# A change to a kernel

A Trainium2 kernel in raw Bass for eight cores. Each change is traced through the code before it is run; then its result is given, and at the end why.

## The inputs

The reference program's inputs, by name, type and shape, before any split over the cores:

~~~text
x: float32 [8, 256, 128]
ctx_1024: float32 [8, 256, 128]
g_xattn: float32 [4]
g_ffn: float32 [4]
L0_xattn_igate_kernel: float32 [384, 4]
L0_xattn_igate_bias: float32 [4]
L0_xattn_fgate_kernel: float32 [384, 4]
L0_xattn_fgate_bias: float32 [4]
L0_xattn_rms_scale: float32 [32]
L0_ffn_router_w: float32 [128, 8]
L0_ffn_w1: float32 [8, 128, 512]
L0_ffn_b1: float32 [8, 512]
L0_ffn_w2: float32 [8, 512, 128]
L0_ffn_b2: float32 [8, 128]
L0_ffn_gamma: float32 [8, 128]
L0_ffn_beta: float32 [8, 128]
L1_xattn_Wq: float32 [128, 128]
L1_xattn_Wk: float32 [128, 128]
L1_xattn_Wv: float32 [128, 128]
L1_ffn_router_w: float32 [32, 128]
L1_ffn_router_bias: float32 [32]
L1_ffn_gate_w: float32 [32, 128, 128]
L1_ffn_up_w: float32 [32, 128, 128]
L1_ffn_down_w: float32 [32, 128, 128]
L1_ffn_sgate_w: float32 [512, 128]
L1_ffn_sup_w: float32 [512, 128]
L1_ffn_sdown_w: float32 [128, 512]
L2_xattn_Wq: float32 [128, 128]
L2_xattn_Wkv: float32 [16, 128]
L2_xattn_Wc: float32 [128, 128]
L2_ffn_q_w: float32 [128, 128]
L2_ffn_q_b: float32 [128]
L2_ffn_k_w: float32 [128, 64]
L2_ffn_k_b: float32 [64]
L2_ffn_v_w: float32 [128, 64]
L2_ffn_v_b: float32 [64]
L2_ffn_o_w: float32 [128, 128]
L2_ffn_o_b: float32 [128]
L2_ffn_router_w: float32 [128, 8]
L2_ffn_router_b: float32 [8]
L2_ffn_w1: float32 [8, 128, 256]
L2_ffn_b1: float32 [8, 256]
L2_ffn_w2: float32 [8, 256, 128]
L2_ffn_b2: float32 [8, 128]
L3_xattn_Wq: float32 [128, 128]
L3_xattn_bq: float32 [128]
L3_xattn_Wk: float32 [128, 128]
L3_xattn_bk: float32 [128]
L3_xattn_Wv: float32 [128, 128]
L3_xattn_bv: float32 [128]
L3_ffn_gate_w: float32 [8, 128]
L3_ffn_lb_bias: float32 [8]
L3_ffn_w1: float32 [8, 128, 128]
L3_ffn_w2: float32 [8, 128, 128]
L3_ffn_cfc: float32 [128, 128]
L3_ffn_cproj: float32 [128, 128]
~~~

## The kernel

This version passes the check below. Parts that the changes do not touch are left out, as marked.

~~~python
from contextlib import ExitStack
import numpy as np
import concourse.bass as bass
from concourse import mybir
F32 = mybir.dt.float32
F16 = mybir.dt.float16
BF16 = mybir.dt.bfloat16
U32 = mybir.dt.uint32
ALU = mybir.AluOpType
ACT = mybir.ActivationFunctionType
X_AXIS = mybir.AxisListType.X
CORES = 8
P = 128
N, D = 256, 128
T = N // P
NHEAD = 16
BLK = 32
HG = P // BLK
GROUPS = NHEAD // HG
# ... lines 20 to 22 left out
SHIFT = 1024.0
W_SCALE = 64.0
# ... lines 25 to 30 left out
class Steps:
    def __init__(self, sem):
        self.sem, self.n = sem, 0
    def inc(self, ins):
        ins.then_inc(self.sem, 1)
        self.n += 1
    def link(self, eng, ins):
        ins.then_inc(self.sem, 1)
        self.n += 1
        eng.wait_ge(self.sem, self.n)
# ... lines 41 to 43 left out
    st = k.dve_steps
# ... lines 45 to 62 left out
def warm_up(nc, k, products, bank=5):
# ... lines 64 to 85 left out
class Loads:
# ... lines 87 to 91 left out
        self.s_hi, self.s_lo = k.sem("piece_hi"), k.sem("piece_lo")
        self.pieces = []
# ... lines 94 to 98 left out
    def whole(self, nc, sp, name, dst, src):
# ... lines 100 to 105 left out
    def make_hi(self, nc, act, p, part=0, parts=1, scale=True):
        _, _, n, at = self.pieces[p]
        if part == 0:
            act.wait_ge(self.s_piece[p % RING], 16 * (p // RING + 1))
        a, b = n * part // parts, n * (part + 1) // parts
        piece = self.k.ring[:, p % RING, a:b]
        ins = nc.scalar.activation(self.k.w_hi[:, at + a:at + b], piece, ACT.Copy, scale=W_SCALE)
        if scale:
            ins = nc.scalar.activation(piece, piece, ACT.Copy, scale=W_SCALE)
        if part == parts - 1:
            ins.then_inc(self.s_hi, 1)
    def make_lo(self, nc, pool, p, part=0, parts=1):
        _, _, n, at = self.pieces[p]
        if part == 0:
            pool.wait_ge(self.s_hi, p + 1)
        a, b = n * part // parts, n * (part + 1) // parts
        ins = nc.gpsimd.tensor_tensor(self.k.w_lo[:, at + a:at + b], self.k.ring[:, p % RING, a:b], self.k.w_hi[:, at + a:at + b],
                                      ALU.subtract)
        if part == parts - 1:
            ins.then_inc(self.s_lo, 1)
    def scale_lo(self, nc, dve, p):
        _, _, n, at = self.pieces[p]
# ... lines 128 to 162 left out
def mlstm(nc, k, prep):
    NH, HD = 4, 32
# ... lines 165 to 182 left out
    s_ctp, s_ctx, s_wkv, s_mask, s_g, s_a, s_abs, s_soft, s_top, s_em, s_ntop, s_tp, s_cols, s_v, s_st, s_lg, s_d, s_c, s_o, s_n, s_sq, s_ss, s_rs = [
        k.sem("l0x_" + n) for n in ("ctx_tp", "ctxT", "kv_gates", "mask", "gates", "a", "abs_f", "softplus", "m", "exp_m", "neg_top",
# ... lines 185 to 190 left out
    def tensor(pe):
# ... lines 192 to 204 left out
        nc.tensor.matmul(gates, wg[:, 0, :], k.xnT[:, :], start=False, stop=True).then_inc(s_g, 1)
        def scores(r):
# ... lines 207 to 209 left out
            nc.tensor.matmul(st[:, N:W3], k.ctxT[hs, P:N], k.xnT[hs, P:N], start=True, stop=True).then_inc(s_st, 1)
        def mask(r):
            nc.tensor.matmul(lg_bank(r)[:, 0:W3], k.identb[:, :], k.cmask[:, :], start=True, stop=False, skip_group_check=True)
        def log_decay(r):
# ... lines 214 to 216 left out
            nc.tensor.matmul(lg[:, N:W3], sel, rows[:, P:N], start=False, stop=True, skip_group_check=True).then_inc(s_lg, 1)
        def weigh(r):
            pe.wait_ge(s_c, r + 1)
            c = cT[r % 2]
            nc.tensor.matmul(out[:, 0, r, :], c[:, 0:P], Vm[:, 0, r, :], start=True, stop=True)
            nc.tensor.matmul(out[:, 1, r, :], c[:, P:N], Vm[:, 0, r, :], start=True, stop=False)
            nc.tensor.matmul(out[:, 1, r, :], c[:, N:W3], Vm[:, 1, r, :], start=False, stop=True).then_inc(s_o, 1)
        def turn(i, src):
            for t in range(T):
                at = NH * (2 * i + t)
                ins = nc.tensor.transpose(cols_psum[:, at:at + NH], src[:, t * P:(t + 1) * P], k.ident[0:NH, 0:NH])
            ins.then_inc(s_tp, 1)
# ... lines 229 to 252 left out
    def scalar(act):
        st = k.act_steps
# ... lines 255 to 258 left out
        nc.scalar.activation(k.ctxT[:, :], k.ps[:, 5, 0:N], ACT.Copy).then_inc(s_ctx, 1)
# ... lines 260 to 263 left out
        nc.scalar.activation(soft, e1, ACT.Ln, bias=1.0).then_inc(s_soft, 1)
        nc.scalar.preload_act_table_set("exp_and_others")
        nc.scalar.activation(k.tanh_g[:, :], k.g_all, ACT.Tanh).then_inc(k.s_tanh, 1)
        L.make_hi(nc, act, 0, scale=False)
        act.wait_ge(s_top, 1)
        nc.scalar.activation(em, m_, ACT.Exp, scale=-1.0).then_inc(s_em, 1)
        L.make_hi(nc, act, 1, scale=False)
        act.wait_ge(s_cols, 1)
        for r in range(NH):
# ... lines 273 to 277 left out
            nc.scalar.activation(dT[r % 2][:, N:W3], lg[:, N:W3], ACT.Exp, bias=aT[:, 1, r:r + 1]).then_inc(s_d, 1)
        nc.scalar.preload_act_table_set("sqrt_and_others")
        L.make_hi(nc, act, 2, scale=False)
        act.wait_ge(s_n, 1)
        nc.scalar.activation(squares, out[:, :, :, 0:HD], ACT.Square).then_inc(s_sq, 1)
        L.make_hi(nc, act, 3, 0, 2, scale=False)
        act.wait_ge(s_ss, 1)
        nc.scalar.activation(ss, ss, ACT.Sqrt).then_inc(s_rs, 1)
        L.make_hi(nc, act, 3, 1, 2, scale=False)
# ... lines 287 to 292 left out
    def vector(dve):
        st = k.dve_steps
# ... lines 295 to 300 left out
        nc.vector.tensor_copy(k.identh[:, :], k.ident).then_inc(k.s_identh, 1)
# ... lines 302 to 307 left out
        nc.vector.scalar_tensor_tensor(e1, f_min, -1.0, f_min, ALU.mult, ALU.min).then_inc(s_abs, 1)
# ... lines 309 to 312 left out
        nc.vector.scalar_tensor_tensor(a_, k.ps[i_row, 6, 0:N], k.gate_b[i_row, 0:1], cs, ALU.add, ALU.subtract).then_inc(s_a, 1)
# ... lines 314 to 317 left out
        nc.vector.tensor_scalar(ntop, top, -1.0, None, ALU.mult).then_inc(s_ntop, 1)
# ... lines 319 to 324 left out
        for r in range(NH):
# ... lines 326 to 329 left out
            nc.vector.scalar_tensor_tensor(cT[r % 2], k.ps[:, r, 0:W3], SCALE, dT[r % 2], ALU.mult, ALU.mult).then_inc(s_c, 1)
        L.scale_lo(nc, dve, 1)
        dve.wait_ge(s_o, NH)
        summed = out[:, :, :, 0:HD]
        at = k.attn[:, :, :].rearrange("p t (h e) -> p t h e", h=NH)
# ... lines 335 to 351 left out
class Feed:
    def __init__(self, nc, k, tag, ln, E, K, kind, router, bias=None, guard=None):
        self.nc, self.k, self.tag, self.ln, self.E, self.K, self.kind = nc, k, tag, ln, E, K, kind
        self.router, self.bias, self.guard = router, bias, guard
        self.s_xh, self.s_xl, self.s_logits, self.s_arg, self.s_exp, self.s_G = k.feed_sems
        self.at = ("l0f", "l1f", "l2f", "l3f").index(tag) + 1
# ... lines 358 to 369 left out
    def turned_scalar(self, act):
        nc, k = self.nc, self.k
        for t in range(T):
            act.wait_ge(k.ln_tp, T * self.ln + t + 1)
            nc.scalar.activation(k.xh[:, t * P:(t + 1) * P], turned(k, self.ln, t), ACT.Copy).then_inc(self.s_xh, 1)
            nc.scalar.activation(k.xnT[:, t * P:(t + 1) * P], turned(k, self.ln, t), ACT.Copy).then_inc(k.ln_T, 1)
        nc.scalar.preload_act_table_set("gelu_and_others" if self.kind == "softmax_top" else "exp_and_others")
    def inputs_vector(self, dve):
        k = self.k
        for t in range(T):
            dve.wait_ge(k.ln_T, T * self.ln + t + 1)
            cols = slice(t * P, (t + 1) * P)
            self.nc.vector.tensor_tensor(k.xl[:, cols], k.xnT[:, cols], k.xh[:, cols], ALU.subtract).then_inc(self.s_xl, 1)
# ... lines 383 to 388 left out
    def exp_scalar(self, act):
# ... lines 390 to 392 left out
        elif self.kind == "sigmoid":
            self.nc.scalar.activation(self.ex, self.raw, ACT.Exp, scale=-1.0).then_inc(self.s_exp, 1)
# ... lines 395 to 398 left out
    def pick_vector(self, dve):
        nc, st, E, K = self.nc, self.k.dve_steps, self.E, self.K
# ... lines 401 to 411 left out
        if self.kind == "softmax_top":
            nc.vector.tensor_tensor(self.one, self.top[:, :, 0], self.top[:, :, 1], ALU.subtract)
            st.link(dve, nc.vector.tensor_tensor(self.ex, logits, self.top[:, :, 0:1].to_broadcast([P, T, E]), ALU.subtract))
            nc.vector.scalar_tensor_tensor(self.ex, self.one.unsqueeze(2).to_broadcast([P, T, E]), 0.5, self.ex,
                                           ALU.mult, ALU.add).then_inc(self.s_arg, 1)
        elif self.kind != "sigmoid":
            nc.vector.tensor_tensor(self.ex, logits, self.top[:, :, 0:1].to_broadcast([P, T, E]), ALU.subtract).then_inc(self.s_arg, 1)
# ... lines 419 to 423 left out
    def weigh_vector(self, dve, midway=None, scale=1.0):
        nc, k, st, E = self.nc, self.k, self.k.dve_steps, self.E
# ... lines 426 to 428 left out
        if self.kind == "softmax_top":
            st.link(dve, nc.vector.scalar_tensor_tensor(pm, ex, 1.0, self.mask, ALU.add, ALU.mult))
            dve.wait_ge(k.s_tanh, 1)
            nc.vector.tensor_scalar(k.G[:, :, 0:E], pm, 0.5, scale, ALU.mult, ALU.mult).then_inc(self.s_G, 1)
            dve.wait_ge(self.s_G, self.at)
# ... lines 434 to 450 left out
        nc.vector.scalar_tensor_tensor(k.G[:, :, 0:E], pm, scale, by_token, ALU.mult, ALU.mult).then_inc(self.s_G, 1)
        dve.wait_ge(self.s_G, self.at)
    def up(self, pe, out, col):
        nc, k = self.nc, self.k
        at = k.up_at[self.tag] + col
# ... lines 456 to 458 left out
def normed_experts(nc, k, ln, prep=(), packs=()):
# ... lines 460 to 471 left out
    s_up, s_act, s_xb, s_R, s_var, s_std, s_rs, s_fw, s_gtp, s_gT, s_beta = [k.sem(f"{tag}_{n}") for n in (
        "up", "hidden", "residual", "summed", "var", "var_eps", "rstd", "gated_rstd", "gates_tp", "gates_T", "beta")]
    s_dn, k.l0f_var = k.l0f_downs, s_var
    bank = lambda e, b: k.ps[:, b, 0:N]
    down = lambda e: k.ps[:, 4 + e % R, 0:N].rearrange("p (t d) -> p t d", t=T)
    def tensor(pe):
# ... lines 478 to 493 left out
        for e in range(E + 1):
# ... lines 495 to 500 left out
            if e == 2:
                pe.wait_ge(f.s_G, f.at)
# ... lines 503 to 512 left out
    def guard(act, e):
        act.wait_ge(s_var, e + 1)
        nc.scalar.activation(frs[e % 2], fmv[e % 2][:, :, 1], ACT.Identity, bias=k.norm_eps).then_inc(s_std, 1)
    def scalar(act):
# ... lines 517 to 521 left out
        for e in range(E):
            if e >= R:
                act.wait_ge(s_dn, e - R + 1)
            for b in range(NF):
                i = e * NF + b
                act.wait_ge(s_up, i + 1)
                nc.scalar.activation(H[e % R][:, b, :], k.ps[:, b, 0:N], ACT.Gelu, bias=b1[:, i:i + 1],
                                     scale=1.0 / W_SCALE).then_inc(s_act, 1)
# ... lines 530 to 533 left out
            if e == 2:
                act.wait_ge(s_gtp, 1)
                nc.scalar.activation(gT, k.ps[0:E, 6, 0:N], ACT.Copy).then_inc(s_gT, 1)
# ... lines 537 to 539 left out
        nc.scalar.activation(frs[1], fmv[1][:, :, 1], ACT.Sqrt, bias=k.norm_eps).then_inc(s_std, 1)
    def pool(pool):
# ... lines 542 to 550 left out
        for e in range(E):
            if e + 2 < E:
                residual(e + 2)
            if e < E - 1:
# ... lines 555 to 557 left out
                if e == 0:
                    pool.wait_ge(f.s_G, f.at)
                nc.gpsimd.tensor_tensor(fw[e % 2], frs[e % 2], k.G[:, :, e:e + 1].rearrange("p t e -> p (t e)"), ALU.mult).then_inc(s_fw, 1)
    def vector(dve):
        st = k.dve_steps
# ... lines 563 to 566 left out
        f.weigh_vector(dve, scale=k.tanh_g[:, 1:2])
        for p in (2, 3):
            L.scale_lo(nc, dve, p)
        def stats(e):
            dve.wait_ge(s_dn, e + 1)
            dve.wait_ge(s_xb, e + 1)
            nc.vector.tensor_tensor(Rs[e % 2], down(e), xb[e % 2], ALU.add).then_inc(s_R, 1)
# ... lines 574 to 600 left out
                st.link(dve, nc.vector.tensor_tensor(k.x[:, :, :], k.x[:, :, :], k.ps[:, 7, 0:N].rearrange("p (t d) -> p t d", t=T), ALU.add))
            if e:
                weighted(e - 1)
    return dict(tensor=tensor, scalar=scalar, gpsimd=pool, vector=vector)
# ... lines 605 to 611 stand in the diff
        self.RAW = self.LAG + 2
        self.s_up, self.s_act, self.s_raw, self.s_dn, self.s_sum, self.s_Gtp, self.s_GT, self.s_b2 = [k.sem(f"{tag}_{n}") for n in (
            "up", "act", "hidden", "down", "added", "gates_tp", "gates_T", "output_bias")]
# ... lines 615 to 619 left out
        self.scale = k.tanh_mix[:, 0:1] if kind == "gelu" else k.tanh_g[:, gi:gi + 1]
# ... lines 621 to 654 left out
    def down(self, pe, u):
        nc, k = self.nc, self.k
        if u == 0:
            pe.wait_ge(k.loads.s[self.tag + "_dn"], 16)
# ... lines 659 to 662 left out
        if u >= 2:
            pe.wait_ge(self.s_sum, u - 1)
# ... lines 665 to 677 left out
        k.loads.need(pe, self.tag, (max(b for _, bs in banks for b in bs) + 1) * P - 1)
# ... lines 679 to 683 left out
        for bank, blocks in banks:
# ... lines 685 to 687 left out
    def turn_gates(self, pe):
        nc, k, f = self.nc, self.k, self.f
        pe.wait_ge(f.s_G, f.at)
# ... lines 691 to 693 left out
    def scalar(self, act):
# ... lines 695 to 697 left out
        for s in self.steps():
            if s < U:
                bank, n = self.banks(s)[0][0], self.cols(s)
                act.wait_ge(self.s_up, per * s + 1)
                if self.kind == "gelu":
                    if s >= self.RAW:
                        act.wait_ge(self.s_dn, s - self.RAW + 1)
                    for i in range(2):
                        b = self.units[s][0] * 2 + i
                        nc.scalar.activation(self.raw[s % self.RAW][:, i * N:(i + 1) * N], k.ps[:, bank, i * N:(i + 1) * N],
                                             ACT.Gelu, bias=self.b1[:, b:b + 1], scale=1.0 / W_SCALE).then_inc(self.s_act, 1)
                else:
                    if s >= 2:
                        act.wait_ge(self.s_raw, s - 1)
                    nc.scalar.activation(self.sg[s % 2][:, 0:n], k.ps[:, bank, 0:n],
                                         ACT.Silu if self.kind == "swiglu" else ACT.Relu, scale=1.0 / W_SCALE).then_inc(self.s_act, 1)
            if self.b2 is not None and s == self.LAG + 1:
                act.wait_ge(self.s_Gtp, 1)
                nc.scalar.activation(k.GTf[0:8, :], k.ps[0:8, 5, 0:N], ACT.Copy).then_inc(self.s_GT, 1)
            for p in [p for at, p in self.make if at == s]:
                k.loads.make_hi(nc, act, p)
# ... lines 719 to 727 stand in the diff
        nc, k, n = self.nc, self.k, self.cols(u)
        dve.wait_ge(self.s_act, u + 1)
        dve.wait_ge(self.s_up, len(self.banks(0)) * (u + 1))
        if u >= self.RAW:
            dve.wait_ge(self.s_dn, u - self.RAW + 1)
        nc.vector.scalar_tensor_tensor(self.raw[u % self.RAW][:, 0:n], k.ps[:, self.banks(u)[-1][0], 0:n], 1.0 / W_SCALE,
                                       self.sg[u % 2][:, 0:n], ALU.mult, ALU.mult).then_inc(self.s_raw, 1)
    def add(self, dve, u):
        nc, k, st = self.nc, self.k, self.k.dve_steps
        dve.wait_ge(self.s_dn, u + 1)
        last = u == len(self.units) - 1
        for n, blocks in enumerate(self.sums(u)):
            g = blocks[0][0] // 2 if self.kind == "gelu" else blocks[0][0] - len(self.shared_experts())
            for t in range(T):
# ... lines 742 to 744 left out
                if last and n == len(self.sums(u)) - 1 and self.done is not None:
                    ins.then_inc(self.done, 1)
# ... lines 747 to 749 left out
            elif n == len(self.sums(u)) - 1:
                ins.then_inc(self.s_sum, 1)
                dve.wait_ge(self.s_sum, u + 1)
# ... lines 753 to 755 left out
        nc, k, f, st, U = self.nc, self.k, self.f, self.k.dve_steps, len(self.units)
# ... lines 757 to 797 left out
        ins = nc.scalar.activation(a.V[:, t, :, 0:a.dv], values_psum(k, a, bank, t), ACT.Copy)
    return ins
class ContextKeys:
    def __init__(self, nc, k, a, part, bank, place=None):
        self.nc, self.k, self.a, self.part, self.bank = nc, k, a, part, bank
        self.place = part if place is None else place
        self.s_p, self.s_hi, self.s_packed = a.key_sems[:3]
        self.groups = [(g, k.ps[:, bank, c:c + N]) for g, c in ((2 * part, 0), (2 * part + 1, N))] if part < 2 else None
    def tensor(self, pe):
        nc, k, a = self.nc, self.k, self.a
        pe.wait_ge(k.loads.s[a.in_sem], 16)
# ... lines 809 to 818 left out
    def scalar(self, act):
        nc, k, a = self.nc, self.k, self.a
        act.wait_ge(self.s_p, self.place + 1)
        if self.groups:
# ... lines 823 to 826 left out
            for g, kk in self.groups:
                hi = k.hi[:, 4 + g % 2, :]
# ... lines 829 to 834 left out
        ins.then_inc(self.s_hi, 1)
    def vector(self, dve):
# ... lines 837 to 839 left out
        dve.wait_ge(self.s_hi, self.place + 1)
        if a.after is not None:
            dve.wait_ge(a.after.s_place, a.PLACED)
        for g, kk in self.groups:
            hi = k.hi[:, 4 + g % 2, :]
# ... lines 845 to 849 left out
class ContextChoice:
    def __init__(self, nc, k, a, biased, banks):
        self.nc, self.k, self.a, self.biased, self.banks = nc, k, a, biased, banks
        self.s_p, self.s_hi = k.sem("choice_projected"), k.sem("choice_hi")
        self.kv = k.ps[:, banks[1], 0:T * 16].rearrange("p (t e) -> p t e", t=T)
    def tensor(self, pe):
        nc, k, a = self.nc, self.k, self.a
        pe.wait_ge(k.loads.s[a.in_sem], 16)
# ... lines 858 to 864 left out
    def scalar(self, act):
# ... lines 866 to 870 left out
        nc.scalar.activation(k.Vc[:, :, 0, :], self.kv[:, :, 8:16], ACT.Copy).then_inc(self.s_hi, 1)
        nc.scalar.activation(k.choice[:, :], k.ps[:, self.banks[0], 0:N], ACT.Copy).then_inc(self.s_hi, 1)
    def vector(self, dve):
        nc, k = self.nc, self.k
        dve.wait_ge(self.s_hi, 1)
        nc.vector.tensor_tensor(self.spread(1), self.keys(), self.spread(0), ALU.subtract)
        nc.vector.tensor_tensor(k.Vc[:, :, 1, :], self.kv[:, :, 8:16], k.Vc[:, :, 0, :], ALU.subtract)
        for a in self.biased:
            dve.wait_ge(k.loads.s[a.in_sem], 16)
            nc.vector.tensor_scalar(a.signed[:, 0:4], a.bias[:, 0:4], a.sign_q, None, ALU.mult)
            nc.vector.tensor_scalar(a.signed[:, 4:8], a.bias[:, 4:8], a.sign_k, k.shift_rows, ALU.mult, ALU.add).then_inc(a.s_sb, 1)
class Attention:
# ... lines 883 to 893 stand in the diff
        self.b_mx = self.b_rd = NHEAD * n
        self.b_st = self.b_ex = self.UNITS * n
        if bias is not None:
            self.s_sb, self.signed = k.sem(f"{tag}_signed_bias"), k.signed[:, 8 * (n % 2):8 * (n % 2) + 8]
        if keys == "ctx":
            self.key_sems = [k.sem(f"{tag}_keys_{n}") for n in ("projected", "hi", "packed", "placed")]
            self.s_place = self.key_sems[3]
        if self.own:
            self.s_v, self.s_vc = [k.sem(f"{tag}_values{x}") for x in ("", "_copied")]
# ... lines 903 to 908 left out
        self.mx = k.small[:, 0:16].rearrange("p (r t j) -> p r t j", r=2, t=T)
# ... lines 910 to 922 left out
    def head_keys(self, g, j):
        return self.K[self.head(j), g, :] if self.own else self.k.KZ[:, 0 if self.mqa else g, j, :]
    def q_psum(self, g):
        return self.k.ps[:, (7, 5, 4, 7)[g], 0:N]
    def k_psum(self, g):
        return self.k.ps[:, (7, 5, 4, 7)[g], N:2 * N]
    def proj(self, pe, g):
        nc, k = self.nc, self.k
        if g == 3:
# ... lines 932 to 941 stand in the diff
        for t in range(T):
            out = k.ps[:, 7, t * P:t * P + nv]
            nc.tensor.matmul(out, k.xnT[:, t * P:(t + 1) * P], self.w["v"][:, 0:nv], start=True, stop=False)
            ins = nc.tensor.matmul(out, k.ones[0:1, :], self.bias_v[0:1, 0:nv], start=False, stop=True)
        ins.then_inc(self.s_v, 1)
    def max_scores(self, pe, g, js):
        nc, k = self.nc, self.k
        pe.wait_ge(self.s_prep, self.b_prep + g + 1)
        if self.keys == "ctx" and g == 0 and js[0] == 0:
            pe.wait_ge(self.s_place, self.PLACED)
        for j in js:
            if 4 * g + j >= 2:
                pe.wait_ge(self.s_rd, self.b_rd + 4 * g + j - 1)
            for t in range(T):
                ins = nc.tensor.matmul(k.ps[:, j % 2, t * N:(t + 1) * N], k.Qs[self.rows(j), g, t * P:(t + 1) * P],
                                       self.head_keys(g, j), start=True, stop=True)
            ins.then_inc(self.s_mx, 1)
    def turn(self, pe, g):
        nc, k = self.nc, self.k
        pe.wait_ge(self.s_nm, self.b_nm + g + 1)
        if g:
            pe.wait_ge(self.s_qa, self.b_qa + g)
        if g == 3:
            pe.wait_ge(self.s_ot, self.b_ot + 1)
        for t in range(T):
            ins = nc.tensor.transpose(self.MT[g][:, t * P:(t + 1) * P], k.NM[:, g % 2, t, :], k.identh[:, :])
        ins.then_inc(self.s_mt, 1)
    def scores_T(self, pe, u):
        nc, k, g, hc = self.nc, self.k, u // 2, u % 2
        if hc == 0:
            pe.wait_ge(self.s_qa, self.b_qa + g + 1)
        if g:
            pe.wait_ge(self.s_ex, self.b_ex + u - 1)
        elif hc == 1:
            pe.wait_ge(self.s_prep, self.b_prep + 3)
        for t in range(T):
            for j in (2 * hc, 2 * hc + 1):
# ... lines 979 to 996 stand in the diff
        for t in range(T):
            ins = nc.tensor.transpose(k.ps[:, 2 + t, g * P:(g + 1) * P], self.OS[g][:, t * P:(t + 1) * P], k.ident)
        if g == GROUPS - 1:
            ins.then_inc(self.s_otp, 1)
    def tensor(self, pe):
        nc, k = self.nc, self.k
        pe.wait_ge(self.k.loads.s[self.in_sem], 16)
# ... lines 1004 to 1013 left out
        self.max_scores(pe, 0, (0, 1))
        if self.keys == "ctx":
            self.proj(pe, 2)
        self.max_scores(pe, 0, (2, 3))
# ... lines 1018 to 1040 stand in the diff
        self.weigh(pe, GROUPS - 1)
        for g in (GROUPS - 2, GROUPS - 1):
            self.turn_out(pe, g)
    def proj_hi(self, act, g):
        nc, k = self.nc, self.k
# ... lines 1046 to 1052 stand in the diff
        if self.own:
            if g >= 2:
# ... lines 1055 to 1060 stand in the diff
            self.proj_hi(act, g)
        nc.scalar.preload_act_table_set("exp_and_others")
        if self.mqa:
            self.choice_scalar(act)
        if self.own:
            act.wait_ge(self.s_v, 1)
            values_copy(nc, k, self, 7).then_inc(self.s_vc, 1)
# ... lines 1068 to 1073 stand in the diff
                act.wait_ge(self.s_pv, self.b_pv + u // 2 - 1)
# ... lines 1075 to 1082 stand in the diff
                self.copy_out(act, u // 2 - 1)
        self.copy_out(act, 2)
        self.copy_out(act, 3)
        nc.scalar.preload_act_table_set("sqrt_and_others")
    def copy_out(self, act, g):
        act.wait_ge(self.s_pv, self.b_pv + g + 1)
        self.nc.scalar.activation(self.OS[g], self.OT[g], ACT.Copy).then_inc(self.s_ot, 1)
    def pack(self, dve, g):
        nc, k = self.nc, self.k
        dve.wait_ge(self.s_hi, self.b_hi + g + 1)
        if self.bias is None:
            ins = nc.vector.scalar_tensor_tensor(k.Qs[:, g, :], k.hi[:, g, :], self.sign_q, self.q_psum(g), ALU.mult, ALU.add)
        else:
            ins = nc.vector.scalar_tensor_tensor(k.Qs[:, g, :], self.q_psum(g), self.bias[:, g:g + 1], k.hi[:, g, :], ALU.add, ALU.add)
        if self.own:
            ins = nc.vector.scalar_tensor_tensor(self.K[:, g, :], self.k_psum(g), self.bias[:, 4 + g:5 + g],
                                                 k.hi[:, 4 + g % 2, :], ALU.add, ALU.add)
        if self.mqa and g == 0:
            for j in range(2, HG):
                ins = nc.vector.tensor_copy(k.KZ[self.head(j), 0, j, :], self.chosen_keys[self.head(j), :])
        ins.then_inc(self.s_prep, 1)
    def maxima(self, dve, g, js):
# ... lines 1105 to 1121 stand in the diff
        if g >= 2:
            dve.wait_ge(self.s_st, self.b_st + 2 * g - 2)
        nc.vector.tensor_tensor(k.Qaug[:, g % 2, :], self.MT[g], k.Qs[:, g, :], ALU.add).then_inc(self.s_qa, 1)
    def vector(self, dve):
        nc, k, st, dv = self.nc, self.k, self.k.dve_steps, self.dv
        if self.mqa:
            self.choice_vector(dve)
        self.pack(dve, 0)
        if self.own:
# ... lines 1131 to 1151 stand in the diff
        if self.done is not None:
            ins.then_inc(self.done, 1)
        else:
            st.link(dve, ins)
    def select_sems(self):
        k, tag = self.k, self.tag
        self.s_score, self.s_oh, self.s_ohtp, self.s_ohT, self.s_sel, self.s_chosen = [
            k.sem(f"{tag}_{x}") for x in ("context_scores", "onehot", "onehot_tp", "onehot_T", "selected", "chosen")]
# ... lines 1160 to 1164 left out
    def score_context(self, pe):
        nc, k = self.nc, self.k
        for t in range(T):
            nc.tensor.matmul(k.ps[:, 2 + t, 0:N], k.xnT[:, t * P:(t + 1) * P], k.choice[:, :], start=True, stop=True).then_inc(self.s_score, 1)
# ... lines 1169 to 1186 left out
    def choice_scalar(self, act):
        nc, k = self.nc, self.k
        act.wait_ge(self.s_ohtp, 1)
        nc.scalar.activation(k.P32[:, 1, 0:N].bitcast(F16), self.ohTp, ACT.Copy).then_inc(self.s_ohT, 1)
# ... lines 1191 to 1194 left out
        nc.scalar.activation(self.V[:, :, 0, 0:8], k.ps[:, 0, 0:T * 8].rearrange("p (t e) -> p t e", t=T),
                             ACT.Copy).then_inc(self.s_chosen, 1)
    def choice_vector(self, dve):
        nc, k, st = self.nc, self.k, self.k.dve_steps
# ... lines 1199 to 1213 left out
def attention_stage(nc, k, a, add, prep=(), pieces=(), after=None):
    def tensor(pe):
        ln_tensor(nc, k, pe, a.ln, prep, after)
        a.tensor(pe)
    def scalar(act):
# ... lines 1219 to 1228 stand in the diff
        k.dve_steps.link(dve, nc.vector.scalar_tensor_tensor(k.x[:, :, :], k.attn[:, :, :], k.tanh_g[:, add:add + 1], k.x[:, :, :],
                                                             ALU.mult, ALU.add))
    return dict(tensor=tensor, scalar=scalar, gpsimd=pool, vector=vector)
def projected_attention_stage(nc, k, a, add, w_out, later, prep=()):
    s_at = a.done
    s_tp, s_T, s_o = [k.sem(f"{a.tag}_{n}") for n in ("attn_tp", "attn_T", "projected")]
# ... lines 1235 to 1247 left out
    def scalar(act):
        ln_scalar(nc, k, act, a.ln, prep)
        a.scalar(act)
        act.wait_ge(s_tp, 1)
        nc.scalar.activation(k.attnT[:, :], k.ps[:, 0, 0:N], ACT.Copy).then_inc(s_T, 1)
# ... lines 1253 to 1258 stand in the diff
        dve.wait_ge(s_o, 1)
        k.dve_steps.link(dve, nc.vector.scalar_tensor_tensor(k.x[:, :, :], k.ps[:, 1, 0:N].rearrange("p (t d) -> p t d", t=T),
                                                             k.tanh_g[:, add:add + 1], k.x[:, :, :], ALU.mult, ALU.add))
    return dict(tensor=tensor, scalar=scalar, gpsimd=pool, vector=vector)
class Latent:
    def __init__(self, nc, k, a, w_out, b_out):
        self.nc, self.k, self.a, self.w_out, self.b_out = nc, k, a, w_out, b_out
        self.s_at = a.done
        self.s_tp, self.s_T, self.s_o, self.s_out = [k.sem(f"{a.tag}_{n}") for n in ("attn_tp", "attn_T", "projected", "tokens_T")]
        self.rows = NHEAD * a.dv
def latent_stage(nc, k, lat, g, prep=()):
# ... lines 1270 to 1282 left out
    def scalar(act):
# ... lines 1284 to 1286 left out
        nc.scalar.activation(k.attnT[0:rows, :], k.ps[0:rows, 0, 0:N], ACT.Copy).then_inc(lat.s_T, 1)
        act.wait_ge(lat.s_o, 1)
        nc.scalar.activation(k.xh[:, :], k.ps[:, 1, 0:N], ACT.Identity, bias=lat.b_out).then_inc(g.f.s_xh, T)
# ... lines 1290 to 1295 stand in the diff
        a.vector(dve)
        g.f.pads_vector(dve)
        dve.wait_ge(lat.s_out, 1)
        nc.vector.tensor_tensor(k.xl[:, :], k.xnT[:, :], k.xh[:, :], ALU.subtract).then_inc(g.f.s_xl, T)
# ... lines 1300 to 1311 left out
    out, at = {}, 0
# ... lines 1313 to 1316 left out
def program(nc, d, out):
    with ExitStack() as ctx:
        k = Ctx()
        k.d = d
        def sb(name, shape, dt=F32):
            return ctx.enter_context(nc.sbuf_tensor(name, shape, dt))
        k.sem = lambda name: ctx.enter_context(nc.semaphore(name))
        k.x, k.xn, k.ctx, k.attn = [sb(n, [P, T, D]) for n in ("x", "xn", "ctx", "attn")]
        k.xnT, k.ctxT, k.attnT = [sb(n, [P, N]) for n in ("xnT", "ctxT", "attnT")]
# ... lines 1326 to 1329 left out
        k.Qs, k.hi = sb("Qs", [P, GROUPS, N], F16), sb("hi", [P, GROUPS + 2, N], F16)
# ... lines 1331 to 1336 left out
        k.identh = sb("identh", [P, P], F16)
# ... lines 1338 to 1344 left out
        k.up_at, k.dn, at = {}, {}, [0, 0]
# ... lines 1346 to 1348 left out
        at = [0, 0]
# ... lines 1350 to 1354 left out
        k.Qaug, k.NM = sb("Qaug", [P, 2, N], F16), sb("NM", [P, 2, T, P], F16)
        k.choice, k.Kc, k.Vc = sb("choice", [P, N]), sb("Kc", [P, T, P], F16), sb("Vc", [P, T, 2, 8], F16)
        V8, V1 = sb("V8", [P, T, NHEAD, BLK]), sb("V1", [P, T, 1, BLK])
        k.P32, k.PH, k.PL = sb("P32", [P, 4, 1024]), sb("PH", [P, 4, 1024], F16), sb("PL", [P, 4, 1024], F16)
        own_keys = k.PL[:, 2:3, :].rearrange("p a (g n) -> p (a g) n", g=GROUPS)
        k.shift_zeros = k.NM[:, :, :, :].rearrange("p r t n -> p (r t n)")
        k.PH_f32, k.PL_f32 = [b[:, :, :].rearrange("p a b -> p (a b)").bitcast(F32) for b in (k.PH, k.PL)]
        V4 = k.PH_f32[:, 4 * N:8 * N].rearrange("p (t h e) -> p t h e", t=T, h=NHEAD)
        k.signed = sb("signed", [P, 16])
        k.G, k.GTf = sb("G", [P, T, 32]), sb("GTf", [8, N])
        k.misc, k.small, k.idx_i = sb("misc", [P, 480]), sb("small", [P, 128]), sb("idx_i", [P, T * 8], U32)
# ... lines 1366 to 1377 stand in the diff
        k.loads = Loads(nc, k)
        pairs = lambda a, b: [(e, e + 1) for e in range(a, b, 2)]
        l1, l2, l3 = [k.loads.first[t] for t in ("l1f", "l2f", "l3f")]
        att = [Attention(nc, k, 0, "l1x", 2, 8, 8, float(1 / np.sqrt(8.0)), w["l1x"], context_keys, V8, "l1x", "ctx"),
               Attention(nc, k, 1, "l2x", 4, 8, 8, float(1 / np.sqrt(8.0)), w["l2x"], None, V1, "l2x", "chosen", done=k.sem("l2x_attn")),
               Attention(nc, k, 2, "l2m", 5, 4, 4, 0.5, w["l2m"], own_keys, V4, "l2m", "own", bias=w["l2m"]["bias"],
# ... lines 1384 to 1400 stand in the diff
                  attention_stage(nc, k, att[0], 2, [ContextChoice(nc, k, att[1], att[2:], (0, 1))], (4, 5, 6), k.l0f_var),
                  gated_stage(nc, k, 3, gated[0], late[0:1]),
                  projected_attention_stage(nc, k, att[1], 4, w["l2x"]["out"], att[2], late[1:2]),
                  latent_stage(nc, k, latent, gated[1], late[2:3]), attention_stage(nc, k, att[3], 6), gated_stage(nc, k, 7, gated[2])]
        with nc.Block() as block:
            @block.sync
            def _(sp):
                k.loads.sync(nc, sp, att)
# ... lines 1409 to 1425 left out
            def _(pool):
                nc.gpsimd.memset(k.first_rows, 0.0)
                nc.gpsimd.memset(k.ln_eps[:, :], LN_EPS).then_inc(k.s_eps, 1)
                nc.gpsimd.memset(k.PH_f32[:, N:2 * N], 0.0)
                nc.gpsimd.memset(k.shift_zeros.bitcast(F32), 0.0).then_inc(k.s_fill, 1)
# ... lines 1431 to 1436 stand in the diff
                    nc.gpsimd.memset(V[:, :, :, dv + 1:BLK], 0.0)
                Vm = k.P32[:, 2, 0:T * 4 * 33].rearrange("p (t h e) -> p t h e", t=T, h=4)
                nc.gpsimd.memset(Vm[:, :, :, 32:33], 1.0).then_inc(k.s_fill, 1)
                pool.wait_ge(k.s_fill, 2)
                nc.gpsimd.memset(k.Kc[:, :, :].rearrange("p t (j r) -> p (t j) r", r=BLK)[:, :, 0:2], SHIFT)
# ... lines 1442 to 1446 left out
    at = 0
# ... lines 1448 to 1452 left out
def layouts(i):
# ... lines 1454 to 1475 left out
    for n, (kd, lo) in enumerate(((8, 2), (8, 1), (4, 2), (4, 1))):
# ... lines 1477 to 1505 left out
    o["l2m"] = joined(L2M, dict(
        q=blocks(half(i["L2_ffn_q_w"]), 4), k=blocks(i["L2_ffn_k_w"], 4), v=f(i["L2_ffn_v_w"]),
        bias=bias_cols(half(i["L2_ffn_q_b"]), i["L2_ffn_k_b"], 4), bias_v=f(i["L2_ffn_v_b"]).reshape(1, -1), out=f(i["L2_ffn_o_w"]),
        out_b=f(i["L2_ffn_o_b"]).reshape(P, 1), router=f(i["L2_ffn_router_w"]), router_b=spread(i["L2_ffn_router_b"]),
        b1=hidden_cols(i["L2_ffn_b1"]), b2=f(i["L2_ffn_b2"])))
    o["l3x"] = joined(L3X, dict(
        q=blocks(i["L3_xattn_Wq"], 8), k=blocks(i["L3_xattn_Wk"], 8), v=f(i["L3_xattn_Wv"]),
        bias=bias_cols(i["L3_xattn_bq"], i["L3_xattn_bk"], 8), bias_v=f(i["L3_xattn_bv"]).reshape(1, -1),
# ... lines 1514 to 1530 left out
~~~

## The check

Each version is built for the chip and then run in the instruction-level simulator with its race detector on. The run must end, and the outputs must be finite and agree with the reference within bounds. A version can fail by a data race, a semaphore race, a deadlock, NaN or inf, wrong values, a read of memory that it has not written, or a refusal by the build. The simulator fills memory that was never written with NaN and refuses most reads of bytes that still belong to an earlier tile. The race detector takes semaphore waits and drains, with what follows from them, as order. Queue order serves between TensorE's matmuls and transposes, except in the row-tile case below; on another engine it does not order a compute instruction's write after an earlier compute instruction's read, whatever the distance. It also counts as data races, when nothing orders them, two engines on one PSUM bank and 32-partition quadrant, reads included; two matmuls from different row tiles of one tiling mode into one bank and quadrant; and two Pool instructions in which different Q7 cores both read or both write the same 16 partitions, the cores being counted from each operand's start partition. A wait on an engine's compute instruction covers its earlier compute instructions. Most reads of SBUF or PSUM bytes last written under another tensor's name are refused, padding included.

## Change 1, to the kernel above

~~~diff
--- before.py
+++ after.py
@@ -605,7 +605,7 @@
 class Gated:
     LAG = 2
     def __init__(self, nc, k, tag, kind, gi, units, shared, feed, b1=None, b2=None, make=(), ln=None, src=None, done=None):
-        self.done, self.late = done, None
+        self.done = done
         self.nc, self.k, self.tag, self.kind, self.gi, self.f = nc, k, tag, kind, gi, feed
         self.units, self.shared, self.b1, self.b2, self.make, self.ln, self.src = units, shared, b1, b2, make, ln, src
         self.ring = 3 if kind == "swiglu" else 4
@@ -719,9 +719,6 @@
         if self.done is None:
             nc.scalar.preload_act_table_set("sqrt_and_others")
     def pool(self, pool):
-        if self.late is not None:
-            pool.wait_ge(self.f.s_G, self.f.at)
-            self.k.loads.make_lo(self.nc, pool, self.late)
         for _, p in self.make:
             self.k.loads.make_lo(self.nc, pool, p)
     def hidden(self, dve, u):
@@ -883,11 +880,13 @@
     PLACED = 16 * NHEAD
     UNITS = 2 * GROUPS
     def __init__(self, nc, k, n, tag, ln, kd, dv, scale, w, K, V, in_sem, keys, bias=None, bias_v=None, done=None):
-        self.done, self.after, self.split = done, None, None
+        self.done, self.after = done, None
         self.nc, self.k, self.n, self.tag, self.ln, self.kd, self.dv, self.scale = nc, k, n, tag, ln, kd, dv, scale
         self.w, self.K, self.V, self.in_sem, self.keys, self.bias, self.bias_v = w, K, V, in_sem, keys, bias, bias_v
         self.own, self.mqa = keys == "own", keys == "chosen"
         self.sign_q, self.sign_k = [k.signs[:, c:c + 1] for c in ((0, 1) if kd == 8 else (2, 3))]
+        self.summed = () if self.own else (2, 3)
+        self.s_sum = k.sem(f"{tag}_hi_summed_{n}")
         (self.s_pj, self.s_hi, self.s_prep, self.s_mx, self.s_rd, self.s_nm, self.s_mt, self.s_qa, self.s_st, self.s_ex,
          self.s_pv, self.s_ot, self.s_otp) = k.attention_sems
         self.b_pj = self.b_hi = self.b_prep = self.b_nm = self.b_mt = self.b_qa = self.b_pv = self.b_ot = GROUPS * n
@@ -932,10 +931,16 @@
             pe.wait_ge(self.s_prep, self.b_prep + 1)
             if self.own:
                 pe.wait_ge(self.s_vc, 1)
-        ins = nc.tensor.matmul(self.q_psum(g), self.w["q"][:, g * P:(g + 1) * P], k.xnT[:, :], start=True, stop=True)
+        ins = nc.tensor.matmul(self.q_psum(g), self.w["q"][:, g * P:(g + 1) * P], k.xnT[:, :], start=True,
+                               stop=g not in self.summed, skip_group_check=True)
         if self.own:
             ins = nc.tensor.matmul(self.k_psum(g), self.w["k"][:, g * P:(g + 1) * P], k.xnT[:, :], start=True, stop=True)
         ins.then_inc(self.s_pj, 1)
+    def add_hi(self, pe, g):
+        nc, k = self.nc, self.k
+        pe.wait_ge(self.s_hi, self.b_hi + g + 1)
+        ins = nc.tensor.matmul(self.q_psum(g), k.identh[:, :], k.hi[:, g, :], start=False, stop=True, skip_group_check=True)
+        ins.then_inc(self.s_sum, 1)
     def own_values(self, pe):
         nc, k, nv = self.nc, self.k, NHEAD * self.dv
         pe.wait_ge(self.s_prep, self.b_prep + 1)
@@ -979,18 +984,19 @@
                 ins = nc.tensor.matmul(k.ps[:, 2 + j, t * N:(t + 1) * N], self.head_keys(g, j)[:, t * P:(t + 1) * P],
                                        k.Qaug[self.rows(j), g % 2, :], start=True, stop=True)
         ins.then_inc(self.s_st, 1)
-    def weigh(self, pe, g):
+    def weigh(self, pe, g, parts=range(T)):
         nc, k = self.nc, self.k
         pe.wait_ge(self.s_ex, self.b_ex + 2 * g + 2)
-        if g >= 2:
+        if g >= 2 and 0 in parts:
             pe.wait_ge(self.s_ot, self.b_ot + g - 1)
         at = 2 * (g % 2)
         probs = k.P32[:, at:at + 2, :].rearrange("p u (j s q) -> p (u j) s q", j=2, s=T)
-        for s in range(T):
+        for s in parts:
             for j in range(HG):
                 ins = nc.tensor.matmul(self.OT[g][self.head(j), :], self.V[:, s, 0 if self.mqa else HG * g + j, :], probs[:, j, s, :],
                                        start=(s == 0), stop=(s == T - 1))
-        ins.then_inc(self.s_pv, 1)
+        if T - 1 in parts:
+            ins.then_inc(self.s_pv, 1)
     def turn_out(self, pe, g):
         nc, k = self.nc, self.k
         pe.wait_ge(self.s_ot, self.b_ot + g + 1)
@@ -1018,23 +1024,34 @@
         if self.own:
             self.own_values(pe)
         else:
+            self.add_hi(pe, 2)
             self.proj(pe, 3)
         self.max_scores(pe, 1, (0, 1))
-        for u in range(self.UNITS):
-            g, hc = u // 2, u % 2
-            if hc == 0:
+        if not self.own:
+            self.add_hi(pe, 3)
+        for g in range(GROUPS):
+            turn_first = self.own and g == 0
+            if turn_first:
                 self.turn(pe, g)
-                if 0 < g < GROUPS - 1:
-                    self.max_scores(pe, g + 1, (2,))
-            self.scores_T(pe, u)
-            if self.own and u == 0:
+            if g + 1 < GROUPS:
+                self.max_scores(pe, g + 1, (2,))
+            if not turn_first:
+                self.turn(pe, g)
+            if g + 1 < GROUPS:
+                self.max_scores(pe, g + 1, (3,))
+            if 0 < g < GROUPS - 1:
+                self.weigh(pe, g - 1, (0,))
+            self.scores_T(pe, 2 * g)
+            if self.own and g == 0:
                 self.proj(pe, 3)
-            if hc == 0 and g + 1 < GROUPS:
-                self.max_scores(pe, g + 1, (3,) if g else (2, 3))
-            if hc == 1 and g >= 1:
-                self.weigh(pe, g - 1)
-            if hc == 1 and g + 2 < GROUPS:
-                self.max_scores(pe, g + 2, (0, 1))
+            if g + 2 < GROUPS:
+                self.max_scores(pe, g + 2, (0,))
+            self.scores_T(pe, 2 * g + 1)
+            if g + 2 < GROUPS:
+                self.max_scores(pe, g + 2, (1,))
+            if 0 < g < GROUPS - 1:
+                self.weigh(pe, g - 1, (1,))
+        self.weigh(pe, GROUPS - 2)
         pe.wait_ge(self.s_ex, self.b_ex + self.UNITS - 1)
         for g in range(GROUPS - 2):
             self.turn_out(pe, g)
@@ -1046,7 +1063,9 @@
         act.wait_ge(self.s_pj, self.b_pj + g + 1)
         if self.bias is not None and g == 0:
             act.wait_ge(self.s_sb, 1)
-        if self.bias is None:
+        if self.bias is None and g in self.summed:
+            ins = nc.scalar.activation(k.hi[:, g, :], self.q_psum(g), ACT.Identity, scale=self.sign_q)
+        elif self.bias is None:
             ins = nc.scalar.activation(k.hi[:, g, :], self.q_psum(g), ACT.Copy)
         else:
             ins = nc.scalar.activation(k.hi[:, g, :], self.q_psum(g), ACT.Identity, bias=self.signed[:, g:g + 1], scale=self.sign_q)
@@ -1055,6 +1074,15 @@
                 act.wait_ge(self.s_prep, self.b_prep + g - 1)
             ins = nc.scalar.activation(k.hi[:, 4 + g % 2, :], self.k_psum(g), ACT.Identity, bias=self.signed[:, 4 + g:5 + g], scale=self.sign_k)
         ins.then_inc(self.s_hi, 1)
+    def pack_summed(self, act, g):
+        nc, k = self.nc, self.k
+        act.wait_ge(self.s_sum, self.summed.index(g) + 1)
+        act.wait_ge(self.s_prep, self.b_prep + g)
+        if self.bias is None:
+            ins = nc.scalar.activation(k.Qs[:, g, :], self.q_psum(g), ACT.Copy)
+        else:
+            ins = nc.scalar.activation(k.Qs[:, g, :], self.q_psum(g), ACT.Identity, bias=self.bias[:, g:g + 1])
+        ins.then_inc(self.s_prep, 1)
     def scalar(self, act):
         nc, k = self.nc, self.k
         for g in range(2 if self.keys == "ctx" else 3):
@@ -1068,6 +1096,8 @@
         for g in range(2 if self.keys == "ctx" else 3, GROUPS):
             if not (self.own and g == 3):
                 self.proj_hi(act, g)
+        for g in self.summed:
+            self.pack_summed(act, g)
         for u in range(self.UNITS):
             act.wait_ge(self.s_st, self.b_st + u + 1)
             if u >= 4:
@@ -1075,8 +1105,6 @@
             hc = u % 2
             s = k.ps[:, 2 + 2 * hc:4 + 2 * hc, :].rearrange("p a b -> p (a b)")
             nc.scalar.activation(k.P32[:, u % 4, :], s, ACT.Exp, scale=self.scale).then_inc(self.s_ex, 1)
-            if self.split is not None and u < 4:
-                k.loads.make_hi(nc, act, self.split, u, 4)
             if self.own and u == 1:
                 self.proj_hi(act, 3)
             if u in (3, 5):
@@ -1105,17 +1133,31 @@
         nc, k = self.nc, self.k
         for j in js:
             dve.wait_ge(self.s_mx, self.b_mx + 4 * g + j + 1)
+            if g >= 2 and j == 0:
+                dve.wait_ge(self.s_nm, self.b_nm + g - 1)
             nc.vector.tensor_reduce(self.mx[:, g % 2, :, j], k.ps[:, j % 2, :].rearrange("p (t n) -> p t n", t=T), X_AXIS,
                                     ALU.max).then_inc(self.s_rd, 1)
+    def shift_parts(self, g):
+        nm = self.k.NM[:, g % 2, :, :].rearrange("p t (j r) -> p t j r", r=BLK)
+        return nm[:, :, :, 0], nm[:, :, :, 1], self.mx[:, g % 2, :, :]
+    def shifts_pool(self, pool, g):
+        nc, k = self.nc, self.k
+        hi, lo, mx = self.shift_parts(g)
+        down, whole = k.shift_down[:, :, :], k.shift_whole[:, :, :]
+        pool.wait_ge(self.s_rd, self.b_rd + 4 * g + 4)
+        if g >= 2:
+            pool.wait_ge(self.s_mt, self.b_mt + g - 1)
+        nc.gpsimd.tensor_tensor(hi, mx, down, ALU.mult)
+        k.pool_steps.link(pool, nc.gpsimd.tensor_tensor(whole, mx, down, ALU.mult))
+        nc.gpsimd.tensor_tensor(lo, whole, hi, ALU.subtract).then_inc(self.s_nm, 1)
     def shifts(self, dve, g):
         nc, k, st = self.nc, self.k, self.k.dve_steps
+        hi, lo, mx = self.shift_parts(g)
         dve.wait_ge(self.s_rd, self.b_rd + 4 * g + 4)
-        if g >= 2:
-            dve.wait_ge(self.s_mt, self.b_mt + g - 1)
-        nm = k.NM[:, g % 2, :, :].rearrange("p t (j r) -> p t j r", r=BLK)
-        mx = self.mx[:, g % 2, :, :]
-        st.link(dve, nc.vector.tensor_scalar(nm[:, :, :, 0], mx, -1.0 / SHIFT, None, ALU.mult))
-        nc.vector.scalar_tensor_tensor(nm[:, :, :, 1], mx, -1.0 / SHIFT, nm[:, :, :, 0], ALU.mult, ALU.subtract).then_inc(self.s_nm, 1)
+        dve.wait_ge(self.s_nm, self.b_nm + g)
+        dve.wait_ge(self.s_mt, self.b_mt + g - 1)
+        st.link(dve, nc.vector.tensor_scalar(hi, mx, -1.0 / SHIFT, None, ALU.mult))
+        nc.vector.scalar_tensor_tensor(lo, mx, -1.0 / SHIFT, hi, ALU.mult, ALU.subtract).then_inc(self.s_nm, 1)
     def shift_q(self, dve, g):
         nc, k = self.nc, self.k
         dve.wait_ge(self.s_mt, self.b_mt + g + 1)
@@ -1131,21 +1173,17 @@
             self.maxima(dve, 0, (0, 1))
         self.pack(dve, 1)
         self.maxima(dve, 0, range(2 if self.own else 0, HG))
-        for g in range(GROUPS):
-            self.shifts(dve, g)
-            if g == 0:
+        for g in range(GROUPS - 1):
+            ahead = 1 if self.own and g == 0 else 2
+            if self.own and g == 0:
                 self.pack(dve, 2)
-            elif g + 1 < GROUPS:
-                self.maxima(dve, g + 1, (0,))
+            self.maxima(dve, g + 1, range(ahead))
             self.shift_q(dve, g)
-            if g == 1 and self.own:
+            if self.own and g == 1:
                 self.pack(dve, 3)
-            if g == 0:
-                if not self.own:
-                    self.pack(dve, 3)
-                self.maxima(dve, 1, range(HG))
-            elif g + 1 < GROUPS:
-                self.maxima(dve, g + 1, range(1, HG))
+            self.maxima(dve, g + 1, range(ahead, HG))
+        self.shifts(dve, GROUPS - 1)
+        self.shift_q(dve, GROUPS - 1)
         dve.wait_ge(self.s_otp, self.n + 1)
         st.link(dve, nc.vector.reciprocal(self.rs, self.O[:, :, :, dv]))
         ins = nc.vector.tensor_tensor(self.attn, self.O[:, :, :, 0:dv], self.rs.unsqueeze(3).to_broadcast([P, T, NHEAD, dv]), ALU.mult)
@@ -1219,10 +1257,12 @@
         ln_scalar(nc, k, act, a.ln, prep)
         a.scalar(act)
     def pool(pool):
-        for g in range(GROUPS if pieces else 0):
-            pool.wait_ge(a.s_nm, a.b_nm + g + 1)
-            for i in range(3 * g, 3 * g + 3):
-                k.loads.make_lo(nc, pool, pieces[i // 4], i % 4, 4)
+        for g in range(GROUPS):
+            if g < GROUPS - 1:
+                a.shifts_pool(pool, g)
+            if pieces:
+                for i in range(3 * g, 3 * g + 3):
+                    k.loads.make_lo(nc, pool, pieces[i // 4], i % 4, 4)
     def vector(dve):
         ln_vector(nc, k, dve, a.ln, prep)
         a.vector(dve)
@@ -1253,6 +1293,8 @@
     def pool(pool):
         nc.gpsimd.memset(later.V[:, :, :, later.dv:later.dv + 1], 1.0)
         nc.gpsimd.memset(later.V[:, :, :, later.dv + 1:BLK], 0.0).then_inc(k.s_fill, 1)
+        for g in range(GROUPS - 1):
+            a.shifts_pool(pool, g)
     def vector(dve):
         ln_vector(nc, k, dve, a.ln, prep)
         a.vector(dve)
@@ -1290,6 +1332,8 @@
         nc.scalar.activation(k.xnT[:, :], k.ps[:, 1, 0:N], ACT.Identity, bias=lat.b_out).then_inc(lat.s_out, 1)
         g.scalar(act)
     def pool(pool):
+        for group in range(GROUPS - 1):
+            a.shifts_pool(pool, group)
         g.pool(pool)
     def vector(dve):
         ln_vector(nc, k, dve, a.ln, prep)
@@ -1366,12 +1410,13 @@
         k.cmask = k.Qaug[:, :, :].rearrange("p r n -> p (r n)").bitcast(BF16)[:, 0:N + P]
         k.identb, k.tanh_g, k.mhalf = sb("identb", [P, P], BF16), sb("tanh_g", [P, 8]), sb("minus_half", [P, 8])
         k.norm_eps = k.mhalf[:, 7:8]
+        k.shift_down, k.shift_whole = [sb(n, [P, T, HG]) for n in ("shift_down", "shift_whole")]
         k.ln_eps, k.tanh_mix = sb("ln_eps", [P, 1]), sb("tanh_mix", [P, 1])
         k.ps = ctx.enter_context(nc.psum_tensor("ps", [P, 8, 512], F32))
         k.ln_var, k.ln_std, k.ln_xn, k.ln_tp, k.ln_T = [k.sem("ln_" + n) for n in ("var", "std", "xn", "tp", "T")]
         k.s_fill, k.s_tanh, k.s_eps, k.s_identh = [k.sem(n) for n in ("fill", "tanh", "eps", "identh")]
         k.l0f_downs, k.s_done, k.s_stored = k.sem("l0f_down"), k.sem("x_done"), k.sem("stored")
-        k.dve_steps, k.act_steps = Steps(k.sem("dve_steps")), Steps(k.sem("act_steps"))
+        k.dve_steps, k.act_steps, k.pool_steps = [Steps(k.sem(n)) for n in ("dve_steps", "act_steps", "pool_steps")]
         k.feed_sems = [k.sem("feed_" + n) for n in ("x_hi", "x_lo", "logits", "exp_arg", "exp", "gates")]
         k.attention_sems = [k.sem("att_" + n) for n in ("proj", "proj_hi", "packed", "max_scores", "maxima", "shifts", "turned",
                                                         "q_shifted", "scores_T", "probs", "weighed", "out_copied", "out_turned")]
@@ -1384,17 +1429,16 @@
                          bias_v=w["l2m"]["bias_v"], done=k.sem("l2m_attn")),
                Attention(nc, k, 3, "l3x", 6, 8, 8, float(1 / np.sqrt(128.0)), w["l3x"], context_keys, V8, "l3x", "ctx", bias=w["l3x"]["bias"],
                          bias_v=w["l3x"]["bias_v"])]
-        att[3].after, att[0].split = att[0], 7
+        att[3].after = att[0]
         feed = [Feed(nc, k, "l1f", 3, 32, 4, "softmax_all", w["l1x"]["router"], w["l1x"]["router_b"], (ALU.max, 1e-12)),
                 Feed(nc, k, "l2f", None, 8, 2, "softmax_all", w["l2m"]["router"], w["l2m"]["router_b"], (ALU.add, 1e-8)),
                 Feed(nc, k, "l3f", 7, 8, 2, "sigmoid", w["l3x"]["router"], w["l3x"]["router_b"], (ALU.add, 1e-6))]
         latent = Latent(nc, k, att[2], w["l2m"]["out"], w["l2m"]["out_b"])
         gated = [Gated(nc, k, "l1f", "swiglu", 3, pairs(0, 36), (0, 1), feed[0], ln=3,
-                       make=list(zip((4, 6, 8, 10, 12, 13, 14, 15, 16), range(l1 + 4, len(k.loads.pieces))))),
+                       make=list(zip((2, 4, 6, 8, 10, 12, 13, 14, 15, 16), range(l1 + 3, len(k.loads.pieces))))),
                  Gated(nc, k, "l2f", "gelu", 5, [(e,) for e in range(8)], (), feed[1], b1=w["l2m"]["b1"],
                        b2=w["l2m"]["b2"][0:8, :], src=latent),
                  Gated(nc, k, "l3f", "relu2", 7, [(0,)] + pairs(1, 9), (0,), feed[2], ln=7, done=k.s_done)]
-        gated[0].late = 7
         early = [ContextKeys(nc, k, att[0], part, (1, 2, 0)[part], place) for place, part in enumerate((2, 0, 1))]
         late = [ContextKeys(nc, k, att[3], part, (1, 1, 0)[part]) for part in range(3)]
         stages = [mlstm(nc, k, early[0:2]), normed_experts(nc, k, 1, early[2:], early[1:2]),
@@ -1431,6 +1475,7 @@
                 nc.gpsimd.memset(k.ones[:, :], 1.0)
                 nc.gpsimd.memset(k.mhalf[:, 0:T], -0.5)
                 nc.gpsimd.memset(k.norm_eps, 1e-6)
+                nc.gpsimd.memset(k.shift_down[:, :, :], -1.0 / SHIFT)
                 nc.gpsimd.memset(k.Kc[:, :, :].rearrange("p t n -> p (t n)").bitcast(F32), 0.0)
                 for V, dv in ((V8, 8), (V1, 8)):
                     nc.gpsimd.memset(V[:, :, :, dv:dv + 1], 1.0)
~~~

### Trace

1. Hunks in order.
- `Gated` loses `late`, and its Pool branch for piece 7 goes.
- `Attention` gains `summed` ((2,3) unless own) and `s_sum`. `proj` leaves the group open for these and `add_hi` adds hi through identh (banks 4, 7).
- `weigh` takes `parts`, with `s_pv` only on the last part.
- The PE loop is reordered: `weigh(g-1,(0,))` before `scores_T(2g)`, part 1 after `scores_T(2g+1)`.
- `proj_hi` scales by sign_q; `pack_summed` on ACT writes Qs and increments s_prep. The split `make_hi` goes.
- `maxima` gains an s_nm wait; `shifts_pool` does g 0..2, and DVE does g=3.
- The DVE loop is reordered; three pool functions call `shifts_pool`.
- There are new tiles shift_down and shift_whole, a pool_steps semaphore and a memset; piece 7 joins `make`.

2. Piece 7: is it still made? `make` starts at `(2, l1 + 3)`, one earlier than before. ACT makes hi at s=2 and Pool makes lo from the same list. If l1 is 4 this is piece 7. Lines 94 to 98 are left out, so l1's value is not printed; the pairing itself is consistent.

3. `add_hi`: does it add or overwrite? `proj(2)` starts bank 4 with start=True; then come only max_scores in banks 0 and 1 (in the chosen stage `choose` before them, which does not write bank 4), then start=False. The bits stay set, so it adds. It waits s_hi b+3, after ACT's read. `proj(3)` in bank 7 waits s_prep b+1, and `add_hi(3)` waits s_hi b+4. The sum is q + hi, as in the old pack. Before `add_hi(2)` needs it, ACT issues hi 2 for both ctx and chosen stages, so no cycle forms here.

4. s_prep: DVE gives 1 and 2; ACT waits b+2, gives 3, waits b+3, gives 4. `scores_T(1)` waits b+3, meaning banks 5 and 4 have been read. Counts keep their order.

5. Pool shifts: down is -1/1024; `link` waits on the second op, so hi and whole are complete before lo reads them. Does the next g write `whole` after lo's read? s_rd b+8 follows `shift_q(0)` on DVE, which waited s_mt b+1, and `turn(0)` waited s_nm b+1, set by lo. Ordered. `mx` for g=2 waits s_nm b+1 and g=3 waits b+2. The shift_down memset precedes the Vm memset, whose increment is covered by `pool.wait_ge(k.s_fill, 2)`. DVE's g=3 waits s_nm b+3, so the two producers of s_nm stay ordered.

6. Progress. Own, g=0: `turn(0)` first, max_scores(1,2) waits s_rd b+5 (maxima(1,0), before shift_q(0)), and max_scores(1,3) waits b+6, after shift_q(0), whose turn is already issued. Ctx: ahead=2 gives b+6 before shift_q(0). Middle g=1: max_scores(2,2) needs b+9 and max_scores(2,3) needs b+10, both from maxima(2,0..1). `weigh(0,(0,))` needs s_ex b+2, from scores_T(0) and (1). At g=3, turn waits s_ot b+1, and copy_out(0) follows s_pv b+1 from weigh(0,(1,)). ACT u=6 needs s_pv b+2, given after scores_T(5). No cycle.

7. Split `weigh`: between part 0 and part 1 PE writes banks 2 to 5 and 0, 1, so the OT bits survive. Sums stand.

8. What did the old place of `weigh` order? Old g=1 and g=2 ran `turn(g)`, `scores_T(2g)` (waits s_qa b+g+1, hence `shift_q(g)` had read MT[g]), then `weigh(g-1)`. Now `weigh(g-1,(0,))` stands between `turn(g)` and `scores_T(2g)`. Its own wait is only s_ex b+2(g-1)+2. Do MT[g] and OT[g-1] share a bank? Their definitions (lines 903 to 908) are left out, so printed waits must settle it.

9. Max scores fill banks 0 and 1 (t*N up to 512), and turned scores fill 2 to 5. At old `turn(2)`, banks 0 and 1 still may hold unread max_scores(3,0..1), and 2 to 5 scores that ACT exp 2 and 3 read; `turn(2)` waits neither. So MT[2] lies in 6 or 7. OT is likewise in 6 or 7, since `weigh` runs among live scores.

10. Old `turn(2)` waits s_nm b+3 and s_qa b+2, with no s_ot, while ACT's copy_out(0) may be reading OT[0]. The kernel before passes, and PE against ACT in one bank and quadrant is a race, so MT[2] is not in OT[0]'s bank. Old `weigh(1)` waits s_ex b+4 while copy_out(0), issued after that exp, may be reading OT[0]. OT[g][head(j), :] covers all quadrants, so OT[1] is not in OT[0]'s bank either. Two banks remain, hence MT[2] and OT[1] share one.

11. New trip g=2 on PE: max_scores(3,2), `turn(2)` (s_mt b+3), max_scores(3,3), `weigh(1,(0,))`, `scores_T(4)`. After s_mt b+3 DVE runs `shift_q(2)`, reading `self.MT[g]`. Does anything hold `weigh(1,(0,))` until that read ends? max_scores(3,3) waits s_rd b+14, which is maxima(3,1); DVE order at g=2 is maxima(3,0..1), shift_q(2), maxima(3,2..3), so b+14 comes before the read. s_ex b+4 comes from scores_T(3), which rests on s_qa b+2. s_qa b+3 is first waited in `scores_T(4)`, afterwards. The PE write of OT[1] and the DVE read of MT[2] are unordered in one bank and all four quadrants. The Trainium skill's PSUM page says such an engine pair on one bank and quadrant raises PSUM_COLLISION even at disjoint columns.

12. Remaining place: at g=1, MT[1] with OT[0]. Own `proj(3)` fills all of bank 7 and is packed only after shift_q(1), so MT[1] is outside bank 7. If OT[0] is in bank 6, the same race appears earlier; if in 7, MT[1] and OT[0] share no bank. Either way step 11 holds.

13. Could pack_summed(3) on bank 7 meet `turn(1)`? MT[1] is not in bank 7, and `turn(2)` follows scores_T(2), which waits s_ex b+1, after pack_summed on ACT. Closed.

14. Weighing: values, counts and progress hold up, and the moved first half of `weigh` loses the s_qa order. It should be reported in the first attention stage as a PSUM bank race between TensorE and VectorE. The remaining doubt is the unseen MT and OT layout, inferred from the old waits.

Verdict before the run: it fails with a data race (chance of passing: 8 in 100).

### Result

The version failed with a data race.

~~~text
PsumBankConflict: PSUM bank conflict (core 0): PE WRITE(ps) and the earlier DVE READ(ps) both use PSUM bank 6, partitions 0-31, and nothing orders them: the earlier instruction is DVE instruction #173 and engine PE is only synchronized with DVE instructions through #172.
Prior Instruction I-2817 : DVE TensorTensor wait:S[att_turned]>=2 out=[dt.float16@Qaug_set+256:[[512, 128], [1, 256]]] in=[dt.float16@ps_set+6656:[[8192, 128], [1, 256]], dt.float16@Qs_set+256:[[1024, 128], [1, 256]]] op=AluOpType.add  update:S[att_q_shifted]++1
Current Instruction I-570 :  PE Matmult wait:S[att_probs]>=2 out=[dt.float32@ps_set+3072:[[4096, 32], [1, 256]]] in=[dt.float32@P32_set:[[4096, 128], [1, 256]], dt.float32@V8_set:[[1024, 128], [1, 32]]] start_tensor_calc=True stop_tensor_calc=False tile_size=(128, 32) tile_position=(0, 0) 
~~~

## Trying a fix

Step 12 left this open, as the earlier form of step 11's race. DVE #173 is `shift_q(1)`, reading MT[1] at fp16 offset 6656, byte 13312, in bank 6. PE I-570 is `weigh(0, (0,))`, writing OT[0] at F32 offset 3072, byte 12288, the same bank. Waiting for s_qa `b_qa + g + 1` before the early half covers both trips.

~~~diff
--- before.py
+++ after.py
@@ -1041,4 +1041,5 @@
                 self.max_scores(pe, g + 1, (3,))
             if 0 < g < GROUPS - 1:
+                pe.wait_ge(self.s_qa, self.b_qa + g + 1)
                 self.weigh(pe, g - 1, (0,))
             self.scores_T(pe, 2 * g)
~~~

The wait puts the MT[g] read before the OT[g-1] write at g=1 and g=2. It adds no cycle: `shift_q(g)` needs only `turn(g)`, earlier score work and packs, all issued before it, and `scores_T(2g)` already waits for the same count. The final `weigh(GROUPS - 2)` follows `scores_T(6)`, so it is covered. What remains is a fault the stop hid, in later stages or in piece 7, whose first index and ring rules are partly left out. Chance of passing: 83 in 100.

The patched version passed the check.

The pass confirms that the added wait puts the bank 6 read before `weigh(0, (0,))`, with no deadlock or wrong value behind it; the patched version was not run on a chip. The patch cures the fault by real order. It gives up the overlap of part 0 with `shift_q(g)` at g=1 and g=2 and keeps the rest of the change. The run does not show that g=2 needs the wait.

## Why change 1 failed

By the Trainium skill's PSUM page, a TensorE write overlapping a VectorE read in one bank and quadrant raises `PSUM_COLLISION` even at disjoint columns, so on a chip a run in which they overlap could end with that error and wrong data (not run). Before the change, `weigh(pe, g - 1)` stood after `scores_T`, whose `pe.wait_ge(self.s_qa, self.b_qa + g + 1)` had already waited for the read. The change put part 0 ahead of that wait, and its own wait on `s_ex` does not cover the read.

The trace in hindsight. The forecast before the run was right, by the right cause. Step 8 decided it, and steps 11 and 14 hold with it. Steps 9 to 12 inferred the layout of `MT` and `OT` from old waits. The result settles step 12's open case: the race is met at g=1, before the g=2 pair that step 11 worked through. That pair, `OT[1]` with `MT[2]`, likely exists as well, but no run shows it. The patched version orders it too, since PE waits for s_qa b+3 before `weigh(1, (0,))`. The pass also closes the doubt about piece 7, under the check.

To carry over. When a PSUM access is moved earlier past another call on its engine, list the waits inside that call. Check whether one of them kept the access off a PSUM bank and quadrant that another engine still reads or writes, even at other columns.
